# A change to a kernel

A Trainium2 kernel in Tile. Each change is traced through the code before it is run; then its result is given, and at the end why.

## The inputs

From the reference program:

~~~python
kernel_name = 'mk_adaln_d2_jaxref_r8_4d150e'
~~~

The reference program's inputs, by name, type and shape:

~~~text
L0_attn_x: float32 [4, 1024, 128]
L0_attn_qkv_w: float32 [384, 128]
L0_attn_out_w: float32 [128, 128]
L0_attn_out_b: float32 [128]
L0_ffn_router_w: float32 [8, 128]
L0_ffn_expert_w1: float32 [8, 512, 128]
L0_ffn_expert_b1: float32 [8, 512]
L0_ffn_expert_w2: float32 [8, 128, 512]
L0_ffn_expert_b2: float32 [8, 128]
L0_c: float32 [4, 128]
L0_wmod: float32 [128, 768]
L1_attn_in_proj_w: float32 [384, 128]
L1_attn_in_proj_b: float32 [384]
L1_attn_out_proj_w: float32 [128, 128]
L1_attn_out_proj_b: float32 [128]
L1_attn_Qp_w: float32 [64, 128]
L1_attn_Qp_b: float32 [64]
L1_attn_Kp_w: float32 [64, 128]
L1_attn_Kp_b: float32 [64]
L1_attn_Vp_w: float32 [128, 128]
L1_attn_Vp_b: float32 [128]
L1_attn_lam: float32 []
L1_attn_ff1_w: float32 [512, 128]
L1_attn_ff1_b: float32 [512]
L1_attn_ff2_w: float32 [128, 512]
L1_attn_ff2_b: float32 [128]
L1_attn_ln1_g: float32 [128]
L1_attn_ln1_b: float32 [128]
L1_attn_ln2_g: float32 [128]
L1_attn_ln2_b: float32 [128]
L1_ffn_Wr: float32 [128, 8]
L1_ffn_W1: float32 [8, 128, 512]
L1_ffn_b1: float32 [8, 512]
L1_ffn_W2: float32 [8, 512, 128]
L1_ffn_b2: float32 [8, 128]
L1_c: float32 [4, 128]
L1_wmod: float32 [128, 768]
~~~

## The kernel

This version passes the check below. Parts that the changes do not touch are left out, as marked.

~~~python
import math
from contextlib import ExitStack
import concourse.bass as bass
import concourse.tile as tile
from concourse import mybir
from concourse.masks import make_causal_mask, make_identity, make_upper_triangular
from concourse._compat import with_exitstack
F32 = mybir.dt.float32
AF = mybir.ActivationFunctionType
ALU = mybir.AluOpType
AX = mybir.AxisListType
PSUM = bass.MemoryType.PSUM
P = 128
B, T, C = 4, 1024, 128
NT = T // P
NH = T // 512
E, FF, NK = 8, 512, 4
H, DH, R = 16, 8, 64
G = 4
KK = int(T * 0.2)
# ... lines 21 to 27 left out
SEEK, AIM, DEV = 5, KK - 8, 0.8532
MID = float(T - (AIM + KK))
WIDE, STAY = 0.5, 0.85
ROWS = ["out_b", "vp_b", "ff2_b", "ln1_g", "ln1_b", "ln2_g", "ln2_b"]
@with_exitstack
def kernel_body(ctx: ExitStack, tc: tile.TileContext, a: dict, out: bass.AP):
    nc = tc.nc
    const = ctx.enter_context(tc.tile_pool(name="const", bufs=1))
    small = ctx.enter_context(tc.tile_pool(name="small", bufs=2))
# ... lines 37 to 95 left out
    place = const.tile([P, 4, 8], F32, name="place")
# ... lines 97 to 99 left out
    for l in range(2):
        base.append(const.tile([P, E], F32, name=f"base{l}"))
# ... lines 102 to 107 left out
    flags = const.tile([P, 2, B, NT], F32, name="flags")
# ... lines 109 to 122 left out
    with tc.tile_pool(name="mod", bufs=2) as mp, tc.tile_pool(
# ... lines 124 to 177 left out
    def normalized(dst, src, name):
        n = src.shape[1]
        st = small.tile([P, n, 6], F32, tag="ln_st", name=f"st_{name}")
        mv = small.tile([P, n, 2], F32, tag="ln_mv", name=f"mv_{name}")
# ... lines 182 to 187 left out
        rs = small.tile([P, n], F32, tag="ln_rs", name=f"rs_{name}")
# ... lines 189 to 196 left out
    def transposed(dst, src, ps, name, scale=None, shift=None):
        for h in range(NH):
            pt = ps.tile([P, 4, P], F32, tag="ms", name=f"pt_{name}{h}")
# ... lines 200 to 207 left out
    def route(l, b, hT, wgt, wgtT, pool, ps, places=None):
        pl = ps.tile([P, NT, E], F32, tag="ms", name=f"pl{l}{b}")
# ... lines 210 to 213 left out
        def new(tag, shape):
            return pool.tile(shape, F32, tag=tag, name=f"{tag}_{l}{b}")
# ... lines 216 to 224 left out
        ex = new("r_ex", [P, NT, E])
# ... lines 226 to 228 left out
        top = new("r_top", [P, NT, 8])
# ... lines 230 to 255 left out
            pp = ps.tile([P, NT, E], F32, tag="ms", name=f"pp{b}")
# ... lines 257 to 263 left out
        if places is not None:
# ... lines 265 to 273 left out
            at = new("r_at", [P, NT, 2])
# ... lines 275 to 277 left out
            nc.vector.tensor_tensor(lg, lg, wide(at[:, :, 0]), ALU.is_equal)
            nc.vector.tensor_tensor(lg, lg, wgt, ALU.mult)
            nc.vector.tensor_reduce(both[:, :, 0], lg, AX.X, ALU.add)
            nc.vector.tensor_reduce(both[:, :, 1], wgt, AX.X, ALU.add)
            nc.vector.tensor_tensor(both[:, :, 1], both[:, :, 1], both[:, :, 0], ALU.subtract)
            nc.vector.tensor_scalar(into, at, 1.0, None, ALU.subtract)
            nc.vector.tensor_scalar(
                outof, at, float(E * PLACES[l]), 1.0, ALU.min, ALU.subtract
            )
            if l == 0:
                nc.vector.tensor_reduce(flags[:, 1, b, :], full, AX.X, ALU.max)
            return
        for h in range(NH):
            pw = ps.tile([P, 4, P], F32, tag="ms", name=f"pw{l}{b}{h}")
# ... lines 292 to 296 left out
    def experts(l, w1, w2, act, run=""):
        with tc.tile_pool(name=f"ffn{l}{run}", bufs=2) as fp, tc.tile_pool(
            name=f"ffn_ps{l}{run}", bufs=2, space=PSUM
        ) as ps, tc.tile_pool(name=f"ffn_ps1{l}{run}", bufs=1, space=PSUM) as ps1:
            hTs, wgts, wgtTs = [], [], []
            for b in range(B):
                xn = fp.tile([P, NT, C], F32, tag="xn", name=f"xn{l}{b}")
                normalized(xn, x[:, b], f"f{l}{b}")
                hT = fp.tile([P, T], F32, tag="hT", bufs=B, name=f"hT{l}{b}")
                transposed(
                    hT, xn, ps, f"f{l}{b}",
                    scale=cols[l][:, 4, b : b + 1], shift=cols[l][:, 3, b : b + 1],
                )
                wgt = fp.tile([P, NT, E], F32, tag="wgt", bufs=B, name=f"wgt{l}{b}")
                wgtT = fp.tile([E, T], F32, tag="wgtT", bufs=B, name=f"wgtT{l}{b}")
                route(l, b, hT, wgt, wgtT, fp, ps)
                hTs.append(hT)
                wgts.append(wgt)
                wgtTs.append(wgtT)
            def up(b, h, e):
                hid = fp.tile([P, NK, 512], F32, tag="hid", bufs=3, name=f"hid{l}{b}{h}{e}")
                for k in range(NK):
# ... lines 319 to 323 left out
                    nc.scalar.activation(
                        hid[:, k, :], ph, act, bias=b1[l][:, e * NK + k : e * NK + k + 1]
                    )
                return hid
            def down(b, h, e, hid, acc):
                py = ps.tile([P, 4, C], F32, tag="py", name=f"py{l}{b}{h}{e}")
# ... lines 330 to 335 left out
                for i in range(4):
                    nc.vector.scalar_tensor_tensor(
                        acc[:, i, :], py[:, i, :], wgts[b][:, 4 * h + i, e : e + 1],
                        acc[:, i, :], ALU.mult, ALU.add,
# ... lines 340 to 361 left out
            for b in range(B):
                for h in range(NH):
# ... lines 364 to 373 left out
    def empty(l):
        for b in range(B):
            n = E * PLACES[l] * C // (P * 256)
            nc.sync.dma_start(
                out=sent[l][b].rearrange("(p n r) c -> p n (r c)", p=P, n=n),
                in_=zero.unsqueeze(1).to_broadcast([P, n, 256]),
            )
    def dispatched(l, b, fp, ps):
# ... lines 382 to 385 left out
        transposed(
            hT, xn, ps, f"f{l}{b}",
            scale=cols[l][:, 4, b : b + 1], shift=cols[l][:, 3, b : b + 1],
# ... lines 389 to 391 left out
        into = fp.tile([P, NT, 2], mybir.dt.int32, tag="into", name=f"into{l}{b}")
        outof = fp.tile([P, NT, 2], mybir.dt.int32, tag="outof", bufs=3, name=f"outof{l}{b}")
# ... lines 394 to 408 left out
    def worked(l, b, w1, w2, b2r, act, fp, ps):
# ... lines 410 to 412 left out
        def up(e):
# ... lines 414 to 418 left out
            pt = ps.tile([P, m, p], F32, tag="ms", name=f"ptg{l}{b}{e}")
# ... lines 420 to 422 left out
            nc.vector.tensor_scalar(
                hs, pt.rearrange("c m p -> c (m p)"), cols[l][:, 4, b : b + 1],
                cols[l][:, 3, b : b + 1], ALU.mult, ALU.add,
            )
            hid = fp.tile([P, NK, n], F32, tag="hid", name=f"hid{l}{b}{e}")
            for k in range(NK):
# ... lines 429 to 432 left out
                nc.scalar.activation(
                    hid[:, k, :], ph, act, bias=b1[l][:, e * NK + k : e * NK + k + 1]
                )
            hid_of[e] = hid
        def down(e):
            hid = hid_of.pop(e)
            py = ps.tile([P, m, C], F32, tag="ms", name=f"py{l}{b}{e}")
# ... lines 440 to 446 left out
            nc.vector.tensor_tensor(y[:p], py[:p], rows_of(b2r[:, e, :], m)[:p], ALU.add)
# ... lines 448 to 458 left out
    def gathered(l, b, fp):
        outof, both = told[l, b]
        for h in range(NH):
            acc = fp.tile([P, 4, C], F32, tag="acc", name=f"acc{l}{b}{h}")
            for i in range(4):
                ys = [fp.tile([P, C], F32, tag="ys", bufs=8, name=f"ys{l}{b}{h}{i}{k}") for k in range(2)]
                for k, y in enumerate(ys):
# ... lines 466 to 476 left out
                nc.vector.scalar_tensor_tensor(
                    acc[:, i, :], ys[1], both[:, 4 * h + i, 1:2], acc[:, i, :],
                    ALU.mult, ALU.add,
# ... lines 480 to 491 left out
    def run(*parts):
        for part in parts:
            for _ in part:
                pass
    def placed(l, act):
        with tc.tile_pool(name=f"w{l}", bufs=1) as wpool, tc.tile_pool(
            name=f"f{l}", bufs=2
        ) as fp, tc.tile_pool(name=f"f{l}_ps", bufs=4, space=PSUM) as ps:
            w1, w2 = expert_weights(l, wpool)
            b2r = wpool.tile([P, E, C], F32, name=f"b2r{l}")
            nc.scalar.dma_start(
                out=b2r,
                in_=a[f"b2_{l}"].rearrange("(o e) c -> o e c", o=1).to_broadcast([P, E, C]),
            )
            run(dispatched(l, 0, fp, ps))
            for b in range(B):
                if b + 1 < B:
# ... lines 509 to 512 left out
            run(gathered(l, B - 1, fp))
    empty(0)
    empty(1)
    with tc.tile_pool(name="a0", bufs=2) as ap, tc.tile_pool(
        name="a0_big", bufs=2, space=PSUM
    ) as psb, tc.tile_pool(name="a0_ps", bufs=2, space=PSUM) as ps:
        scale = 1.0 / math.sqrt(C)
        for b in range(B):
# ... lines 521 to 523 left out
            transposed(
                hT, xn, ps, f"a0{b}", scale=cols[0][:, 1, b : b + 1], shift=cols[0][:, 0, b : b + 1]
# ... lines 526 to 528 left out
            for s, dst in ((0, qT), (1, kT)):
                for h in range(NH):
                    cs = slice(h * 512, (h + 1) * 512)
                    pq = ps.tile([P, 512], F32, tag="ms", name="pq")
# ... lines 533 to 535 left out
                    nc.vector.tensor_copy(dst[:, cs], pq)
            v = ap.tile([P, NT, C], F32, name="v")
            for h in range(NH):
                pv = ps.tile([P, 4, C], F32, tag="ms", name="pv")
# ... lines 540 to 546 left out
            def scores(qt):
# ... lines 548 to 556 left out
                nm = small.tile([P, 1], F32, name="nm0")
                nc.vector.tensor_reduce(nm, pscr[:, :n], AX.X, ALU.max, negate=True)
                nms = small.tile([P, 1], F32, name="nms0")
                nc.vector.tensor_scalar_mul(nms, nm, scale)
                pr = ap.tile([P, T], F32, name="pr")
                z = small.tile([P, 1], F32, name="z0")
                nc.scalar.activation(
                    pr[:, :n], pscr[:, :n], AF.Exp, bias=nms, scale=scale, accum_out=z
                )
                rz = small.tile([P, 1], F32, name="rz0")
                nc.vector.reciprocal(rz, z)
                return qt, pr, rz
            def attend(qt, pr, rz):
# ... lines 570 to 579 left out
                pa = ps.tile([P, P], F32, tag="ms", name="pa")
# ... lines 581 to 586 left out
                po = ps.tile([P, C], F32, tag="ms", name="po")
                nc.tensor.matmul(po, lhsT=aT, rhs=out_w, start=True, stop=True)
                o = ap.tile([P, C], F32, name="o0")
                nc.vector.scalar_tensor_tensor(o, po, rz, row["out_b"], ALU.mult, ALU.add)
# ... lines 591 to 599 left out
    before = tc.dram_tile([B, P, NT * C], F32, name="before")
    for b in range(B):
        nc.sync.dma_start(out=before[b], in_=x[:, b].rearrange("p i c -> p (i c)"))
    placed(0, AF.Gelu)
    def attention(general):
        with tc.tile_pool(name=f"a1{general}", bufs=1) as ap, tc.tile_pool(
            name=f"a1w{general}", bufs=2
        ) as wp, tc.tile_pool(name=f"a1_big{general}", bufs=2, space=PSUM) as psb, tc.tile_pool(
            name=f"a1_st{general}", bufs=2, space=PSUM
        ) as pst, tc.tile_pool(name=f"a1_ps{general}", bufs=1, space=PSUM) as ps:
            rscale = 1.0 / math.sqrt(R)
            v_first = [ap.tile([P, H, 32], F32, name=f"v_first{i}") for i in range(2)]
            v_more = [ap.tile([P, NT - 1, H, DH + 1], F32, name=f"v_more{i}") for i in range(2)]
            sVs = [ap.tile([P, NT, C + 1], F32, name=f"sV{i}") for i in range(2)]
            nmw = [ap.tile([P, 4, 4, 32], F32, name=f"nmw{i}") for i in range(2)]
            for i in range(2):
                nc.gpsimd.memset(nmw[i], 0.0)
                nc.gpsimd.memset(v_first[i], 0.0)
                nc.gpsimd.memset(v_first[i][:, :, DH : DH + 1], 1.0)
                nc.gpsimd.memset(v_more[i][:, :, :, DH : DH + 1], 1.0)
# ... lines 620 to 624 left out
            st = {}
            def normal(dst, src, name):
                mv = small.tile([P, NT, 2], F32, tag=f"mv_{name[:2]}", name=f"mv_{name}")
                bn = small.tile([P, NT, 6], F32, tag=f"st_{name[:2]}", name=f"st_{name}")
                for i in range(NT):
                    nc.vector.bn_stats(bn[:, i, :], src[:, i, :])
                for i in range(NT):
                    nc.vector.bn_aggr(mv[:, i, :], bn[:, i, :])
                rs = small.tile([P, NT], F32, tag=f"rs_{name[:2]}", name=f"rs_{name}")
# ... lines 634 to 645 stand in the diff
                    for k in range(4):
                        nc.tensor.transpose(pt[:, k, :], src[:, 4 * h + k, :], ident)
                    nc.scalar.copy(dst[:, half(h)], pt.rearrange("p k t -> p (k t)"))
                    yield
            def project(b, g):
                hT = st[b]["hT"]
                qg = wp.tile([P, T], F32, tag="qg", name="qg")
                kg = wp.tile([P, T], F32, tag="kg", name="kg")
                for s, dst in ((0, qg), (1, kg)):
                    for h in range(NH):
                        pq = ps.tile([P, 512], F32, tag="ms", name="pqg")
# ... lines 657 to 659 left out
                        nc.scalar.activation(
                            dst[:, half(h)], pq, AF.Identity, bias=in_b[:, s, g : g + 1],
                            scale=1.0 if s else hscale,
                        )
                        yield
                st[b]["qk", g] = qg, kg
            def begin(b):
                o = st[b] = {}
                if b >= 2:
                    hurry(ends[b - 2])
                h_ = o["h_"] = ap.tile([P, NT, C], F32, tag="h_", bufs=2, name="h_")
                yield from normal(h_, x[:, b], f"a1{b}")
# ... lines 672 to 675 left out
                if b:
                    hurry(projects[b - 1, G - 1])
                hT = o["hT"] = ap.tile([P, T], F32, tag="hT1", name="hT1")
                yield from turned(hT, h_)
                for h in range(NH):
                    pv = ps.tile([P, 4, C], F32, tag="ms", name="pvh")
# ... lines 682 to 686 left out
                    pv = pv.rearrange("p k (n d) -> p k n d", d=DH)
                    vb = v_b[:, :, :DH].unsqueeze(1)
                    if h == 0:
                        nc.vector.tensor_tensor(
                            v_first[b % 2][:, :, :DH], pv[:, 0], v_b[:, :, :DH], ALU.add
                        )
                        nc.vector.tensor_tensor(
                            v_more[b % 2][:, :3, :, :DH], pv[:, 1:],
                            vb.to_broadcast([P, 3, H, DH]), ALU.add,
                        )
                    else:
                        nc.vector.tensor_tensor(
                            v_more[b % 2][:, 3:, :, :DH], pv,
                            vb.to_broadcast([P, 4, H, DH]), ALU.add,
# ... lines 701 to 707 stand in the diff
                    for h in range(NH):
                        pq = ps.tile([P, 512], F32, tag="ms", name="pq1")
                        nc.tensor.matmul(pq[:R], lhsT=w, rhs=hT[:, half(h)], start=True, stop=True)
                        nc.scalar.activation(dst[:, half(h)], pq[:R], AF.Identity, bias=bias)
                        yield
                for h in range(NH):
                    pv = ps.tile([P, 4, C], F32, tag="ms", name="pv1")
                    for k in range(4):
                        t0 = (4 * h + k) * P
                        nc.tensor.matmul(
                            pv[:, k, :], lhsT=hT[:, t0 : t0 + P], rhs=vp_w, start=True, stop=True
                        )
                    nc.vector.tensor_tensor(
                        sVs[b % 2][:, fours(h), :C], pv, rows_of(row["vp_b"], 4), ALU.add
# ... lines 722 to 727 stand in the diff
                hT, sQ = o["hT"], o["sQ"]
                pn = ps.tile([P, NT, R], F32, tag="ms", name="pkn")
                for i in range(NT):
                    nc.tensor.matmul(
# ... lines 732 to 738 stand in the diff
                nc.scalar.copy(kn[:, :, :R], pn)
                yield
                pg = ps.tile([R, R + 1], F32, tag="ms", name="pg")
                for i in range(NT):
                    nc.tensor.matmul(
                        pg, lhsT=kn[:, i, :R], rhs=kn[:, i, :], start=(i == 0),
                        stop=(i == NT - 1),
                    )
                gram = small.tile([R, R + 1], F32, name="gram", bufs=1)
                nc.vector.tensor_scalar_mul(gram, pg, 1.0 / T)
                kb = small.tile([R, 2], F32, name="kb", bufs=1)
# ... lines 750 to 756 stand in the diff
                        pu[:R], lhsT=gram[:, :R], rhs=sQ[:, half(h)], start=True, stop=True
                    )
                    nc.vector.tensor_tensor(prod[:, half(h)], pu[:R], sQ[:, half(h)], ALU.mult)
                    yield
                pe = ps.tile([P, NT, 3], F32, tag="ms", name="pe")
                for i in range(NT):
                    cs = slice(i * P, (i + 1) * P)
                    nc.tensor.matmul(
                        pe[:, i, 0:1], lhsT=prod[:, cs], rhs=ones[:R, 0:1], start=True, stop=True
# ... lines 766 to 769 left out
                mo = small.tile([P, NT, 3], F32, name="mo", bufs=1)
                nc.vector.tensor_copy(mo, pe)
                sd = small.tile([P, NT], F32, name="sd", bufs=1)
                nc.vector.tensor_tensor(sd, mo[:, :, 1], mo[:, :, 1], ALU.mult)
                nc.vector.tensor_tensor(sd, mo[:, :, 0], sd, ALU.subtract)
# ... lines 775 to 777 left out
                guess = o["guess"] = small.tile([P, NT, 3], F32, name="guess", bufs=2)
                nc.vector.scalar_tensor_tensor(
                    guess[:, :, 0], sd, DEV, mo[:, :, 2], ALU.mult, ALU.add
                )
                for k, w in ((1, -WIDE), (2, WIDE)):
                    nc.vector.tensor_scalar(
                        guess[:, :, k], sd, w * rscale, 1.0, ALU.mult, ALU.add
                    )
                yield
            def looked_at(b, qt, ex, z):
                o = st[b]
                pk = psb.tile([P, T], F32, tag="big", name="pk")
                for h in range(NH):
                    nc.tensor.matmul(
                        pk[:, half(h)], lhsT=o["sQ"][:, qt * P : (qt + 1) * P],
                        rhs=o["sK"][:, half(h)], start=True, stop=True,
                    )
                nm = small.tile([P, 1], F32, name="nm1")
                nc.vector.tensor_reduce(nm, pk, AX.X, ALU.max, negate=True)
                nms = small.tile([P, 1], F32, name="nms1")
                nc.vector.tensor_scalar_mul(nms, nm, rscale)
# ... lines 799 to 807 stand in the diff
                    pt = ps.tile([P, 4, P], F32, tag="ms", name="ptk")
                    for k in range(4):
                        cs = slice((4 * h + k) * P, (4 * h + k + 1) * P)
                        nc.tensor.transpose(pt[:, k, :], ex[:, cs], ident)
                    nc.scalar.copy(exT[:, fours(h), :], pt)
                    yield
                po = ps.tile([P, C + 1], F32, tag="ms", name="po1")
                for k in range(NT):
                    nc.tensor.matmul(
# ... lines 817 to 822 stand in the diff
                nc.vector.tensor_mul(ro, ro, osig)
# ... lines 824 to 830 stand in the diff
                    looked_at(b, qt, ex, z)
                    if qt == NT - 1:
                        st[b]["seen"] = True
                    lf = rest_tile("lf")
                    nc.gpsimd.memset(lf[:, T:], -1.0)
                    yield
                    for done_ in range(0, KK, 8):
                        src = lf[:, :T] if done_ else ex
                        top = small.tile([P, 8], F32, name="top")
                        nc.vector.max(top, src)
                        n = min(8, KK - done_)
                        if n == 8:
                            nc.vector.match_replace(lf[:, :T], top, src, 0.0)
                        else:
                            nc.vector.memset(top[:, n:], -1.0)
                            nc.vector.match_replace(lf, top, lf, 0.0)
# ... lines 847 to 863 stand in the diff
                    nc.scalar.activation(
                        now[:, i, 0:1], guess[:, qt, 0:1], AF.Exp, bias=nms, scale=rscale
                    )
                    yield
                if four == NT // 4 - 1:
                    st[b]["seen"] = True
                fs = slice(4 * four, 4 * four + 4)
                for t, k, n in ((low, 1, MID - WIDE * 574.0), (high, 2, MID + WIDE * 574.0)):
                    nc.vector.tensor_tensor(
                        t[:, :, 0], now[:, :, 0], guess[:, fs, k], ALU.mult
                    )
# ... lines 875 to 954 stand in the diff
            def hurry(part):
                for _ in part:
                    pass
            def need(b, g):
                if ("qk", g) not in st[b]:
                    hurry(projects[b, g])
                return st[b]["qk", g]
            def shifted(b, g, h, mx):
                nw = nmw[(2 * g + h) % 2]
                nc.vector.tensor_reduce(nw[:, :, :, DH], mx, AX.X, ALU.max, negate=True)
                yield
                pt = ps.tile([P, 4, P], F32, tag="ms", name="ptm")
# ... lines 967 to 970 left out
                qa = wp.tile([P, 512], F32, name="qa")
                nc.vector.tensor_tensor(
                    qa, pt.rearrange("p q t -> p (q t)"), need(b, g)[0][:, half(h)], ALU.add
# ... lines 974 to 976 left out
            def maxima(b, g, h):
                if g == 0:
                    hurry(begins[b])
                qg, kg = need(b, g)
                mx = small.tile([P, 4, 4, 2], F32, name="mxh")
                for q in range(4):
                    t0 = (4 * h + q) * P
                    for kh in range(2):
                        for j0 in (2, 0):
# ... lines 986 to 992 left out
                            nc.vector.tensor_reduce(
                                mx[:, q, j0 : j0 + 2, kh], pm, AX.X, ALU.max
                            )
                            if (q, kh, j0) == (3, 1, 0):
                                shifts[b, g, h] = shifted(b, g, h, mx)
                                urgent.append(shifts[b, g, h])
                            yield
            def weighed(b, g, h, k, j):
                js = slice(32 * j, 32 * j + 32)
                pw = pst.tile([P, 512], F32, tag="st", name="pw")
                nc.tensor.matmul(
                    pw, lhsT=st[b]["qk", g][1][js, k * P : (k + 1) * P],
# ... lines 1005 to 1007 left out
            def values(b, g, h, k):
# ... lines 1009 to 1012 left out
                for j in range(4):
                    if k:
                        v = v_more[b % 2][:, k - 1, 4 * g + j, :]
                        to = pav[32 * j : 32 * j + DH + 1, :]
                    else:
                        v = v_first[b % 2][:, 4 * g + j, :]
                        to = pav[32 * j : 32 * j + 32, :]
                    nc.tensor.matmul(
                        to, lhsT=v, rhs=pr[:, j, :], start=(k == 0), stop=(k == NT - 1)
                    )
                if k == NT - 1:
                    raw = wp.tile([P, 512], F32, name="raw")
                    nc.scalar.copy(raw, pavs.pop((b, g, h)))
# ... lines 1026 to 1032 stand in the diff
                pr = pr.rearrange("p q (j d) -> p q j d", d=32)
                rden = small.tile([P, 4, 4, 1], F32, name="rden")
                nc.vector.reciprocal(rden, pr[:, :, :, DH : DH + 1])
                nc.vector.tensor_tensor(
                    st[b]["cn"][:, fours(h), g], pr[:, :, :, :DH],
                    rden.to_broadcast([P, 4, 4, DH]), ALU.mult,
                )
                yield
            def end(b):
                o = st[b]
                h_, sp = o["h_"], o["sp"]
                cn = o["cn"].rearrange("p i g j d -> p i (g j d)")
                nc.gpsimd.tensor_add(h_, h_, rows_of(o_b))
                nc.gpsimd.tensor_add(sp, sp, h_)
                ctxT = ap.tile([P, T], F32, tag="x1T", name="ctxT")
                yield from turned(ctxT, cn)
                for h in range(NH):
                    pdn = ps.tile([P, 4, C], F32, tag="ms", name="pdn")
# ... lines 1051 to 1056 left out
                    ss = sp[:, fours(h), :]
                    nc.vector.scalar_tensor_tensor(ss, pdn, sig, ss, ALU.mult, ALU.add)
                    yield
                x1 = h_
                yield from normal(x1, sp, f"l1{b}")
# ... lines 1062 to 1065 left out
                x1T = ap.tile([P, T], F32, tag="x1T", name="x1T")
                yield from turned(x1T, x1)
                nc.gpsimd.tensor_add(x1, x1, rows_of(row["ff2_b"]))
                for q in range(4):
                    hid = wp.tile([P, NK, 256], F32, name="hid1", bufs=1)
                    for k0 in range(0, NK, 2):
                        ph = ps.tile([P, 2, 256], F32, tag="ms", name="ph1")
                        for k in range(2):
                            nc.tensor.matmul(
                                ph[:, k, :], lhsT=ff1_w[:, (k0 + k) * P : (k0 + k + 1) * P],
                                rhs=x1T[:, q * 256 : (q + 1) * 256], start=True, stop=True,
                            )
                        for k in range(2):
                            nc.scalar.activation(
                                hid[:, k0 + k, :], ph[:, k, :], AF.Relu,
                                bias=ff1_b[:, k0 + k : k0 + k + 1],
                            )
                        yield
                    pf = ps.tile([P, 2, C], F32, tag="ms", name="pf")
# ... lines 1085 to 1090 left out
                    xs = x1[:, 2 * q : 2 * q + 2, :]
                    nc.vector.tensor_tensor(xs, pf, xs, ALU.add)
                    yield
                yield from normal(sp, x1, f"l2{b}")
                for t in (row["ln2_g"], row["ln2_b"], brow[1][:, b, 0, :]):
                    op = nc.gpsimd.tensor_add if t is row["ln2_b"] else nc.gpsimd.tensor_mul
                    op(sp, sp, rows_of(t))
# ... lines 1098 to 1119 stand in the diff
                    hurry(shifts[b, g, h])
                prs[b, g, h, k] = wp.tile([P, 4, 512], F32, name="prT")
                weighed(b, g, h, k, 0)
                weighed(b, g, h, k, 1)
                next(ahead, None)
# ... lines 1125 to 1131 stand in the diff
                    if next(urgent[0], 0) == 0:
                        urgent.pop(0)
                        if urgent and next(urgent[0], 0) == 0:
                            urgent.pop(0)
                elif g + 1 < G and 2 <= at % 16 <= 6:
                    next(projects[b, g + 1], None)
                weighed(b, g, h, k, 2)
                weighed(b, g, h, k, 3)
                next(ahead, None)
                if b:
                    next(ends[b - 1], None)
                if at >= 36 and b + 1 < B:
                    next(begins[b + 1], None)
                    if at < 48 and at % 2:
# ... lines 1146 to 1161 stand in the diff
    attention(0)
    placed(1, AF.Relu)
    again = const.tile([1, 1], mybir.dt.int32, name="again")
    with tc.tile_pool(name="fl", bufs=1) as fp, tc.tile_pool(
        name="fl_ps", bufs=1, space=PSUM
    ) as ps:
        worst = fp.tile([P, 1], F32, name="worst")
        nc.vector.tensor_reduce(worst, flags, AX.XYZ, ALU.max)
# ... lines 1170 to 1172 left out
        nc.vector.tensor_scalar(again, pf, 0.5, None, ALU.is_gt)
    with tc.If(nc.values_load(again, min_val=0, max_val=1) > 0):
        for b in range(B):
            nc.sync.dma_start(out=x[:, b].rearrange("p i c -> p (i c)"), in_=before[b])
        with tc.tile_pool(name="w0g", bufs=1) as wpool:
# ... lines 1178 to 1180 left out
        with tc.tile_pool(name="w1g", bufs=1) as wpool:
            w1, w2 = expert_weights(1, wpool)
            experts(1, w1, w2, AF.Relu, "g")
def _laid_out(i):
    import numpy as np
    f = {k: np.asarray(v) for k, v in i.items()}
    def heads(w):
        w = w.reshape(G, 4, DH, *w.shape[1:])
        p = np.zeros((G, 4, 32, *w.shape[3:]), w.dtype)
        p[:, :, :DH] = w
        return p.reshape(G, P, *w.shape[3:])
    in_w, in_b = f["L1_attn_in_proj_w"], f["L1_attn_in_proj_b"]
    bq, bk, bv = (heads(in_b[s * C : (s + 1) * C]) for s in range(3))
    bv.reshape(G, 4, 32)[:, :, DH] = 1.0
    o_w = heads(f["L1_attn_out_proj_w"].T)
    o_w[0, DH] = f["L1_attn_out_proj_b"]
    g = {
        "x": f["L0_attn_x"].reshape(B * T, C),
# ... lines 1199 to 1213 left out
        "v_b": bv.reshape(1, G * P),
        "o_w": o_w.transpose(1, 0, 2),
        "qp_w": f["L1_attn_Qp_w"].T,
        "qp_b": f["L1_attn_Qp_b"].reshape(R, 1),
        "kp_w": f["L1_attn_Kp_w"].T,
        "kp_b": f["L1_attn_Kp_b"].reshape(R, 1),
# ... lines 1220 to 1233 left out
def kernel(**inputs):
    import concourse.bacc as _bacc
    import concourse.tile as _tile
    from concourse import mybir as _mybir
    from concourse.bass_utils import run_bass_kernel_spmd as _run
    nc = _bacc.Bacc("TRN2", target_bir_lowering=False, num_devices=1)
    arrays, args = {}, {}
    for name, v in _laid_out(inputs).items():
        arrays[f"in_{name}_dram"] = v
        args[name] = nc.dram_tensor(
            f"in_{name}_dram", v.shape, _mybir.dt.from_np(v.dtype), kind="ExternalInput"
        ).ap()
    out = nc.dram_tensor("out_0_dram", (B * T, C), F32, kind="ExternalOutput").ap()
# ... lines 1247 to 1249 left out
    return r.results[0]["out_0_dram"].reshape(B, T, C)
~~~

## The check

Each version is built for the chip and then run in the instruction-level simulator with its race detector on. The run must end, and the outputs must be finite and agree with the reference within bounds. A version can fail by a data race, a semaphore race, a deadlock, NaN or inf, wrong values, a read of memory that it has not written, or a refusal by the build. The simulator fills memory that was never written with NaN and refuses most reads of bytes that still belong to an earlier tile. Tile gives a tile its slot at its first write; tiles of one tag take their slots in the order in which the code first writes them, while other ready work may be reordered; a deadlock over slots is found when the kernel is built.

## Change 1, to the kernel above

~~~diff
--- before.py
+++ after.py
@@ -634,12 +634,15 @@
                 nc.vector.tensor_scalar_add(rs, mv[:, :, 1], EPS)
                 nc.gpsimd.tensor_tensor(rs, rs, mhalf, ALU.pow)
                 yield
+                nb = small.tile([P, NT], F32, tag=f"nb_{name[:2]}", name=f"nb_{name}")
+                nc.vector.scalar_tensor_tensor(nb, mv[:, :, 0], -1.0, rs, ALU.mult, ALU.mult)
                 for i in range(NT):
-                    nc.vector.tensor_scalar(
-                        dst[:, i, :], src[:, i, :], mv[:, i, 0:1], rs[:, i : i + 1],
-                        ALU.subtract, ALU.mult,
-                    )
-                yield
+                    nc.scalar.activation(
+                        dst[:, i, :], src[:, i, :], AF.Identity, bias=nb[:, i : i + 1],
+                        scale=rs[:, i : i + 1],
+                    )
+                    if i % 4 == 3:
+                        yield
             def turned(dst, src):
                 for h in range(NH):
                     pt = ps.tile([P, 4, P], F32, tag="ms", name="pt1")
@@ -701,7 +704,7 @@
                         )
                     yield
                 while b and "seen" not in st[b - 1]:
-                    next(tops[b - 1])
+                    next(tops[b - 1, len(parts) - 1])
                 sQ = o["sQ"] = ap.tile([R, T], F32, tag="sQ", name="sQ")
                 sK = o["sK"] = ap.tile([R, T], F32, tag="sK", name="sK")
                 for w, bias, dst in ((qp_w, qp_b, sQ), (kp_w, kp_b, sK)):
@@ -722,6 +725,8 @@
                     )
                     yield
                 if not general:
+                    if b >= 2:
+                        hurry(ends[b - 2])
                     yield from guessed(b)
             def guessed(b):
                 o = st[b]
@@ -732,7 +737,7 @@
                         pn[:, i, :], lhsT=hT[:, i * P : (i + 1) * P], rhs=kp_w,
                         start=True, stop=True,
                     )
-                kn = wp.tile([P, T], F32, tag="gs", bufs=1, name="kn")[
+                kn = ap.tile([P, T], F32, tag="x1T", name="kn")[
                     :, : NT * (R + 1)
                 ].rearrange("p (i r) -> p i r", r=R + 1)
                 nc.gpsimd.memset(kn[:, :, R:], 1.0)
@@ -750,7 +755,7 @@
                 nc.vector.tensor_copy(kb[:, 0:1], gram[:, R:])
                 nc.vector.tensor_tensor(kb[:, 1:2], gram[:, R:], kp_b, ALU.add)
                 yield
-                prod = wp.tile([P, T], F32, tag="gs", bufs=1, name="prod")[:R]
+                prod = ap.tile([P, T], F32, tag="x1T", name="prod")[:R]
                 for h in range(NH):
                     pu = ps.tile([P, 512], F32, tag="ms", name="pu")
                     nc.tensor.matmul(
@@ -799,9 +804,9 @@
                 nc.scalar.activation(ex, pk, AF.Exp, bias=nms, scale=rscale, accum_out=z)
                 return nms
             def row_tile(name, **kw):
-                return wp.tile([P, T], F32, tag="exq", bufs=4, name=name)
+                return wp.tile([P, T], F32, tag="exq", bufs=8, name=name)
             def rest_tile(name):
-                return wp.tile([P, T + 8], F32, tag="lfq", bufs=4, name=name)
+                return wp.tile([P, T + 8], F32, tag="lfq", name=name)
             def ended(b, qt, ex, z):
                 exT = wp.tile([P, NT, P], F32, name="exT", bufs=1)
                 for h in range(NH):
@@ -817,6 +822,10 @@
                         po, lhsT=exT[:, k, :], rhs=sVs[b % 2][:, k, :],
                         start=(k == 0), stop=(k == NT - 1),
                     )
+                if "sp" not in st[b]:
+                    if b:
+                        hurry(ends[b - 1])
+                    st[b]["sp"] = ap.tile([P, NT, C], F32, tag="sp", name="sp")
                 ro = small.tile([P, 1], F32, name="ro1")
                 nc.vector.scalar_tensor_tensor(ro, z, 1e-9, po[:, C:], ALU.mult, ALU.add)
                 nc.vector.reciprocal(ro, ro)
@@ -824,7 +833,6 @@
                 nc.vector.tensor_scalar_mul(st[b]["sp"][:, qt, :], po[:, :C], ro)
                 yield
             def every(b):
-                st[b]["sp"] = ap.tile([P, NT, C], F32, tag="sp", bufs=2, name="sp")
                 for qt in range(NT):
                     ex = row_tile("ex")
                     z = small.tile([P, 1], F32, name="z1")
@@ -847,17 +855,15 @@
                         yield
                     nc.vector.tensor_tensor(ex, ex, lf[:, :T], ALU.subtract)
                     yield from ended(b, qt, ex, z)
-            def quick(b):
-                st[b]["sp"] = ap.tile([P, NT, C], F32, tag="sp", bufs=2, name="sp")
-                for four in range(NT // 4):
-                    yield from looked(b, four)
             def looked(b, four):
+                def new(name, shape, dt=F32):
+                    return small.tile(shape, dt, tag=f"{name}{four}", name=name)
                 guess = st[b]["guess"]
                 exs = [row_tile("exq") for _ in range(4)]
-                z = small.tile([P, 4], F32, name="zq")
-                now = small.tile([P, 4, 3], F32, name="now")
-                ends = small.tile([P, 2, 4, 3], F32, name="ends")
-                low, high = ends[:, 0], ends[:, 1]
+                z = new("zq", [P, 4])
+                now = new("now", [P, 4, 3])
+                ends_ = new("ends", [P, 2, 4, 3])
+                low, high = ends_[:, 0], ends_[:, 1]
                 for i, ex in enumerate(exs):
                     qt = 4 * four + i
                     nms = looked_at(b, qt, ex, z[:, i : i + 1])
@@ -875,80 +881,84 @@
                     nc.vector.memset(t[:, :, 1:3], n)
                 for step in range(SEEK):
                     for i, ex in enumerate(exs):
-                        junk = rest_tile("junk")[:, :T]
+                        junk = wp.tile([P, T], mybir.dt.bfloat16, name="junk", bufs=1)
                         nc.scalar.activation(
                             junk, ex, AF.Sign, bias=now[:, i, 0:1], scale=-1.0,
                             accum_out=now[:, i, 1:2],
                         )
-                        if i % 2:
-                            yield
+                        yield
                     nc.vector.tensor_copy(now[:, :, 2], now[:, :, 1])
                     if step:
                         nc.vector.tensor_scalar(
-                            ends[:, :, :, 2], ends[:, :, :, 2], STAY, MID * (1.0 - STAY),
+                            ends_[:, :, :, 2], ends_[:, :, :, 2], STAY, MID * (1.0 - STAY),
                             ALU.mult, ALU.add,
                         )
                     count = now[:, :, 1:2].to_broadcast([P, 4, 3])
                     for t, op in ((low, ALU.is_le), (high, ALU.is_gt)):
-                        side_ = small.tile([P, 4, 3], mybir.dt.int32, name="side_")
+                        side_ = new("side_", [P, 4, 3], mybir.dt.int32)
                         nc.vector.tensor_scalar(side_, count, MID, None, op)
                         nc.vector.copy_predicated(t, side_, now)
                     if step < SEEK - 1:
-                        gap = small.tile([P, 4, 3], F32, name="gap")
+                        gap = new("gap", [P, 4, 3])
                         nc.vector.tensor_tensor(gap, low, high, ALU.subtract)
-                        rg = small.tile([P, 4], F32, name="rg")
+                        rg = new("rg", [P, 4])
                         nc.vector.reciprocal(rg, gap[:, :, 2])
                         nc.vector.scalar_tensor_tensor(
                             rg, low[:, :, 2], MID, rg, ALU.subtract, ALU.mult
                         )
                         nc.vector.tensor_tensor(rg, rg, gap[:, :, 0], ALU.mult)
-                        now = small.tile([P, 4, 3], F32, name="now")
+                        now = new("now", [P, 4, 3])
                         nc.vector.tensor_tensor(now[:, :, 0], low[:, :, 0], rg, ALU.subtract)
                     yield
-                side_ = small.tile([P, 4, 3], mybir.dt.int32, name="side_")
+                side_ = new("side_", [P, 4, 3], mybir.dt.int32)
                 nc.vector.tensor_scalar(
                     side_, low[:, :, 1:2].to_broadcast([P, 4, 3]), float(T - 2 * KK) - 0.5,
                     None, ALU.is_gt,
                 )
                 nc.vector.copy_predicated(high, side_, low)
-                best = small.tile([P, 4, 8], F32, name="best")
-                lfs = []
-                for i, ex in enumerate(exs):
-                    lf = rest_tile("lfq")
-                    nc.gpsimd.memset(lf[:, T:], -1.0)
+                for two in range(0, 4, 2):
+                    end_ = high[:, two : two + 2]
+                    best = new("best", [P, 2, 8])
+                    lfs = []
+                    for i in range(2):
+                        lf = rest_tile("lfq")
+                        nc.gpsimd.memset(lf[:, T:], -1.0)
+                        ex = exs[two + i]
+                        nc.vector.scalar_tensor_tensor(
+                            lf[:, :T], ex, end_[:, i, 0:1], ex, ALU.is_le, ALU.mult
+                        )
+                        nc.vector.max(best[:, i, :], lf[:, :T])
+                        lfs.append(lf)
+                        yield
+                    pick = new("pick", [P, 2, 8])
+                    nc.vector.tensor_tensor(
+                        pick, best, end_[:, :, 0:1].to_broadcast([P, 2, 8]), ALU.is_equal
+                    )
+                    same = new("same", [P, 2])
+                    nc.vector.tensor_reduce(same, pick, AX.X, ALU.add)
+                    more = new("more", [P, 2, 1])
+                    nc.vector.tensor_tensor(more[:, :, 0], end_[:, :, 1], same, ALU.add)
+                    nc.vector.tensor_scalar(more, more, 0.5, KK - 0.5 * T, ALU.mult, ALU.add)
+                    bad = new("bad", [P, 2])
+                    nc.vector.tensor_scalar(bad, more[:, :, 0], 4.0, None, ALU.subtract)
+                    nc.vector.tensor_tensor(bad, bad, bad, ALU.mult)
+                    nc.vector.tensor_scalar(bad, bad, 16.5, None, ALU.is_gt)
                     nc.vector.scalar_tensor_tensor(
-                        lf[:, :T], ex, high[:, i, 0:1], ex, ALU.is_le, ALU.mult
-                    )
-                    nc.vector.max(best[:, i, :], lf[:, :T])
-                    lfs.append(lf)
-                    yield
-                pick = small.tile([P, 4, 8], F32, name="pick")
-                nc.vector.tensor_tensor(
-                    pick, best, high[:, :, 0:1].to_broadcast([P, 4, 8]), ALU.is_equal
-                )
-                same = small.tile([P, 4], F32, name="same")
-                nc.vector.tensor_reduce(same, pick, AX.X, ALU.add)
-                more = small.tile([P, 4, 1], F32, name="more")
-                nc.vector.tensor_tensor(more[:, :, 0], high[:, :, 1], same, ALU.add)
-                nc.vector.tensor_scalar(more, more, 0.5, KK - 0.5 * T, ALU.mult, ALU.add)
-                bad = small.tile([P, 4], F32, name="bad")
-                nc.vector.tensor_scalar(bad, more[:, :, 0], 4.0, None, ALU.subtract)
-                nc.vector.tensor_tensor(bad, bad, bad, ALU.mult)
-                nc.vector.tensor_scalar(bad, bad, 16.5, None, ALU.is_gt)
-                nc.vector.scalar_tensor_tensor(
-                    flags[:, 0, b, fs], same, 7.5, bad, ALU.is_gt, ALU.max
-                )
-                taken = small.tile([P, 4, 8], mybir.dt.int32, name="taken")
-                nc.vector.tensor_tensor(
-                    taken, place, more.to_broadcast([P, 4, 8]), ALU.is_lt
-                )
-                top = small.tile([P, 4, 8], F32, name="topq")
-                nc.vector.memset(top, -1.0)
-                nc.vector.copy_predicated(top, taken, best)
-                for i, (ex, lf) in enumerate(zip(exs, lfs)):
-                    nc.vector.match_replace(lf, top[:, i, :], lf, 0.0)
-                    nc.gpsimd.tensor_tensor(ex, ex, lf[:, :T], ALU.subtract)
-                    yield
+                        flags[:, 0, b, 4 * four + two : 4 * four + two + 2], same, 7.5, bad,
+                        ALU.is_gt, ALU.max,
+                    )
+                    taken = new("taken", [P, 2, 8], mybir.dt.int32)
+                    nc.vector.tensor_tensor(
+                        taken, place[:, :2], more.to_broadcast([P, 2, 8]), ALU.is_lt
+                    )
+                    top = new("topq", [P, 2, 8])
+                    nc.vector.memset(top, -1.0)
+                    nc.vector.copy_predicated(top, taken, best)
+                    for i in range(2):
+                        ex, lf = exs[two + i], lfs[i]
+                        nc.vector.match_replace(lf, top[:, i, :], lf, 0.0)
+                        nc.gpsimd.tensor_tensor(ex, ex, lf[:, :T], ALU.subtract)
+                        yield
                 for i, ex in enumerate(exs):
                     yield from ended(b, 4 * four + i, ex, z[:, i : i + 1])
             urgent = []
@@ -1026,7 +1036,7 @@
                     urgent.append(divided(b, g, h, raw))
             def divided(b, g, h, raw):
                 if (g, h) == (0, 0):
-                    st[b]["cn"] = ap.tile([P, NT, G, 4, DH], F32, tag="cn", bufs=2, name="cn")
+                    st[b]["cn"] = ap.tile([P, NT, G, 4, DH], F32, tag="cn", name="cn")
                 pr = ps.tile([P, 4, P], F32, tag="ms", name="pr")
                 for q in range(4):
                     nc.tensor.transpose(pr[:, q, :], raw[:, q * P : (q + 1) * P], ident)
@@ -1098,22 +1108,28 @@
                     yield
                 nc.gpsimd.tensor_add(x[:, b], x[:, b], sp)
                 yield
+            units = [(b, g, h) for b in range(B) for g in range(G) for h in range(NH)]
+            steps = [(*u, k) for u in units for k in range(NT)]
+            per = len(steps) // B
             begins = {b: begin(b) for b in range(B)}
             ends = {b: end(b) for b in range(B)}
             projects = {(b, g): project(b, g) for b in range(B) for g in range(G)}
-            tops = {b: every(b) if general else quick(b) for b in range(B)}
+            if general:
+                parts = [(every, NT * 32, 0, per)]
+            else:
+                parts = [(looked, 49, 0, 42), (looked, 49, 22, per)]
+            tops = {}
+            for b in range(B):
+                for f, (part, _, _, _) in enumerate(parts):
+                    tops[b, f] = part(b) if general else part(b, f)
             qas, prs, pavs, shifts = {}, {}, {}, {}
-            units = [(b, g, h) for b in range(B) for g in range(G) for h in range(NH)]
-            steps = [(*u, k) for u in units for k in range(NT)]
-            per = len(steps) // B
             ahead = (x for u in units for x in maxima(*u))
             hurry(begins[0])
             for n in range(20):
                 next(ahead)
                 while urgent:
                     hurry(urgent.pop(0))
-            top_pace = (NT * 32 if general else 78) / (per - 1)
-            owed = 0.0
+            owed = [0.0] * len(parts)
             for n, (b, g, h, k) in enumerate(steps):
                 at = n % per
                 if (b, g, h) not in qas:
@@ -1125,7 +1141,8 @@
                 if n:
                     values(*steps[n - 1])
                 if at == 0 and n:
-                    hurry(tops[b - 1])
+                    for f in range(len(parts)):
+                        hurry(tops[b - 1, f])
                     while urgent:
                         hurry(urgent.pop(0))
                 if urgent:
@@ -1146,16 +1163,17 @@
                         next(begins[b + 1], None)
                 if 49 <= at <= 53 and b + 1 < B:
                     next(projects[b + 1, 0], None)
-                owed += top_pace
-                while owed >= 1.0:
-                    owed -= 1.0
-                    next(tops[b], None)
-                if at == per - 1:
-                    owed = 0.0
-                    if b:
-                        hurry(ends[b - 1])
+                for f, (_, pauses, first, last) in enumerate(parts):
+                    if at == 0:
+                        owed[f] = 0.0
+                    if at >= first:
+                        owed[f] += pauses / (last - first - 1)
+                    while owed[f] >= 1.0:
+                        owed[f] -= 1.0
+                        next(tops[b, f], None)
             values(*steps[-1])
-            hurry(tops[B - 1])
+            for f in range(len(parts)):
+                hurry(tops[B - 1, f])
             while urgent:
                 hurry(urgent.pop(0))
             hurry(ends[B - 1])
~~~

### Trace

1. Hunks in order.
- `normal`: new small tile `nb` (tags nb_a1, nb_l1, nb_l2). The apply loop moves from VectorE to `nc.scalar.activation`, with two yields in place of one.
- `begin`: the "seen" loop advances `tops[b - 1, len(parts) - 1]`. There is an extra `hurry(ends[b - 2])` before `guessed`.
- `guessed`: `kn` and `prod` move from wp tag "gs" to ap tag "x1T", which `ctxT` and `x1T` also use.
- `exq` goes 4→8 slots; `lfq` goes 4→2 (wp default).
- `ended`: allocates `sp` (one slot) lazily, after `po`'s matmuls, with `hurry(ends[b - 1])` first.
- `quick` goes. `looked` gets tags per `four`, bf16 `junk`, and lf work in pairs.
- `cn` goes 2→1 slots.
- Driver: two parts per b, (0,42) and (22,64), 49 pauses each. The hurry of `ends[b-1]` at the last step is gone.

2. `normal`. `nb` = mean·(-1)·rs, and the activation gives src·rs − mean·rs, equal to the old (src − mean)·rs up to rounding. The Trainium skill's ScalarE page lets scale and bias be `[128,1]` pointer operands, so `rs[:, i:i+1]` and `nb[:, i:i+1]` are legal. `rs` is written by the gpsimd `pow` before `nb` reads it; Tile orders that cross-engine pair. `mv` is still live. The calls printed have dst different from src.

3. Pauses of `looked`: 4 looks, 5·(4+1)=25 in the search, 2·(2+2)=8 in the pairs, 4·3=12 in `ended`. That makes 49, matching the constant. Pace is 49/41=1.195 for both parts. Part 0 has owed 42·1.195=50.2 by at=41, so it is drained there. Part 1 starts at 22 and drains at 63. At at=0 of the next b both are hurried before `tops[b]` moves.

4. `lfq` has two slots. Could two parts each hold one lf and wait for a second? Each pair needs both lfs, because `pick` reads `best` of both. Interleaved pairs would therefore lock. Part 0 makes lfs in resumes 30 to 37, at about at=25 to 30. Part 1 makes its own from at=22+25=47 on. The only out-of-turn advance is `while b and "seen" not in st[b - 1]`, which for `looked` stops one resume past the looks, before any lf. The hurries at at=0 and at the end run part 0 to exhaustion first. There is no overlap. In `every` one lf is live at a time.

5. `exq`: part 0 takes four slots and part 1 four. The next b's part 0 takes slots whose last reads (the `exT` transposes) stand earlier in code. `exT` with one slot: part 0's `ended` spans at=31 to 41 and part 1's first starts at about at=53. These are disjoint.

6. The sharp place is `ended`. `po` is a "ms" tile of `ps`, `bufs=1`, already written when `hurry(ends[b - 1])` runs. `end` itself writes ms tiles (`pdn`, `ph1`, `pf`). If `end(b-1)` still had such work, its ms tile would wait for `po`. `po`'s last reader writes `sp`, whose one slot waits for `end(b-1)`'s `nc.gpsimd.tensor_add(x[:, b], x[:, b], sp)`. That is a cycle, so the question is whether `end(b-1)` is already exhausted.
- Yields printed in `end`: `turned` 2, pdn 2, `normal` 3, `turned` 2, four q of 3 = 12, `normal` 3, row loop 3, last 1. Sum 28.
- Lines 1062–1065 are left out. They may hold a few more, for instance 2 for a gain-and-bias loop.
- `next(ends[b - 1], None)` runs once per step from at=0, after `hurry(tops[...])`.
- Part 0's first `po` is resume 40: 37 yields, then two transposes' yields. (at+1)·1.195 ≥ 40 first holds at at=33 (40.6; at=32 gives 39.4).
- The tops loop stands after the ends call in a step, so `end(b-1)` has had 34 resumes. Its last work falls in resume 28, or 30 with two unseen yields.

The hurry finds nothing left. Margin is four to six steps, and this closes on the printed pace. For b=3 the arithmetic is the same, since it does not lean on `begin`.

7. `sp` for later rows: part 1's `ended` finds "sp" in `st[b]`. `end(b)` reads `o["sp"]` only from at=0 of b+1, after both parts are hurried, so all eight row blocks are written.

8. `cn` with one slot. `divided(b,0,0)` is queued by `values` of k=7, called at at=8. `end(b-1)` reads `cn` in `turned(ctxT, cn)`, resumes 1 and 2, at at=0 and 1. The old tile's readers all come earlier and need nothing from the new `cn`.

9. Tag "x1T". `guessed(b+1)` is preceded by `hurry(ends[b - 1])` in b+1's terms, so `x1T` of that end is past its readers. `end(b)` starts at at=0 of b+1. Must `guessed(b+1)` be over by then? `maxima` has 16 yields per unit, 128 per b, two taken per step with a lead of 20, so `hurry(begins[b+1])` falls near at=54 of b. It is over. `kn` needs 8·65=520 of 1024 columns. Its last read, the `pg` matmul, precedes `prod`. The memset writes column R and the copy writes :R before `pg`.

10. `sQ`/`sK` with one slot, overwritten by `begin(b+1)`. "seen" now speaks only for part 1's looks. Part 0's four looks end by about at=4, while `begin(b+1)` starts at 36. Part 1 has passed its looks by about at=26. Both sets of readers come first. `projects[b+1, 0]` at at=49 follows 20 resumes of `begin`; one more yield in `normal` does not push `hT` past that.

11. Names: the old local `ends` is renamed `ends_`; `ended` and `begin` resolve the dict. `parts` is bound before `hurry(begins[0])`. No generator reenters itself: `end` calls only `normal` and `turned` on the printed lines.

12. Search operands. `junk` as bf16 is never read; `accum_out` stays in F32 `now`, and the skill says the accumulator adds fp32 results. `end_` is [P,2,3], its broadcast [P,2,8], the flags slice [P,2], `more` [P,2,1]; all agree. `place[:, :2]` needs the same ramp in each of its two groups; its fill lies in left-out lines, but the comparison is a per-row rank against a per-row count. The two loops write flags columns 0..7, all eight. `now` has its three columns written before `copy_predicated` reads them.

13. Space: exq +16 KiB, lfq −8, gs −4, junk +2, sp −4, cn −4; net about −2 KiB, with small tags adding roughly 0.7 KiB before padding. The total cannot be formed.

14. Forecast: no fault found. The riskiest access is the `hurry(ends[b - 1])` held over `po`; it is closed by `next(ends[b - 1], None)` once per step against `(looked, 49, 0, 42)`. A remaining risk is a deadlock there if left-out lines of `end` add many yields. A pass is expected.

Verdict before the run: it passes the check (chance of passing: 83 in 100).

### Result

The version deadlocked.

~~~text
DeadlockException: Deadlock detected!
Tile h__25091 (needed by I-25175, InstActivation from kernel.py::640) is waiting for a slot of tag 'h_' (without tag= or offset=, a tile's tag is its name) of pool 'a11' (bufs=2); all of that tag's slots are held by h__20246, h__22042.
Tile pt1_23687 (needed by I-23688, InstMatmult from kernel.py::650) is waiting for a slot of tag 'ms' of pool 'a1_ps1' (bufs=1); all of that tag's slots are held by po1_23676.
Tile sp_23819 (needed by I-23824, InstTensorScalarPtr from kernel.py::833) is waiting for a slot of tag 'sp' (without tag= or offset=, a tile's tag is its name) of pool 'a11' (bufs=1); all of that tag's slots are held by sp_20770.
Tile lf_25193 (needed by I-25194, InstMemset from kernel.py::843) is waiting for a slot of tag 'lfq' of pool 'a1w1' (bufs=2); all of that tag's slots are held by lf_24496, lf_24808.
If the tiles on a line above must be live at the same time, raise bufs= for their tag or give some of them another tag.
  line 1265, in kernel: with _tile.TileContext(nc) as tc:
~~~

## Trying a fix

Pool `a11` belongs to `attention(1)`, where `every` runs. Step 6 named the cycle but closed it only with the pace of `(looked, 49, 0, 42)`. In `every` one look and 26 extraction yields precede `ended`, so the first `po` stands in resume 30. The pace 256/63 reaches 30 at at=7, when `end(b-1)` has had only 8 of at least 28 resumes. The added `hurry(ends[b - 1])` then emits `pt1_23687` (line 650) behind `po1_23676` in the one `ms` slot. `po1` is released by the write of `sp_23819` (line 833), which waits for `sp_20770`, still used by that `end`. The waits for `h_` and `lfq` follow. The repair must put the hurry where no `ms` tile is open: before `po`, which keeps the single `sp` slot.

~~~diff
--- before.py
+++ after.py
@@ -817,14 +817,14 @@
                     nc.scalar.copy(exT[:, fours(h), :], pt)
                     yield
-                po = ps.tile([P, C + 1], F32, tag="ms", name="po1")
-                for k in range(NT):
-                    nc.tensor.matmul(
-                        po, lhsT=exT[:, k, :], rhs=sVs[b % 2][:, k, :],
-                        start=(k == 0), stop=(k == NT - 1),
-                    )
                 if "sp" not in st[b]:
                     if b:
                         hurry(ends[b - 1])
                     st[b]["sp"] = ap.tile([P, NT, C], F32, tag="sp", name="sp")
+                po = ps.tile([P, C + 1], F32, tag="ms", name="po1")
+                for k in range(NT):
+                    nc.tensor.matmul(
+                        po, lhsT=exT[:, k, :], rhs=sVs[b % 2][:, k, :],
+                        start=(k == 0), stop=(k == NT - 1),
+                    )
                 ro = small.tile([P, 1], F32, name="ro1")
                 nc.vector.scalar_tensor_tensor(ro, z, 1e-9, po[:, C:], ALU.mult, ALU.add)
~~~

All remaining `ms` tiles of `end(b-1)` now stand before `po`, and its last use of the old `sp` stands before the new first write, so neither wait can close a cycle. `exT` stays live through the hurry, but `end` takes no `exT` slot. No tile grows, so the space total is unchanged. `cn` is read in resumes 1 and 2, before its successor. A second fault hidden in the general branch or in values remains possible. Chance of passing: 88 in 100.

The patched version passed the check.

The pass confirms the diagnosis: the one move clears the wait, and the `h_` and `lfq` waits go with it; the patched version was not run on a chip. It cures the fault for the check. In code order, `po` and its eight matmuls now stand behind the remaining work of `end(b-1)`; the single `sp` slot and the rest of the change stay. The printed lines show no other place to mend.

## Why change 1 failed

The deciding rule is that tiles of one tag are first written in code order, so a tile must not be held open in a one-slot tag while later code that needs the same slot has to finish before the tile can be released. It comes from the stated check. Before the change `sp` had `bufs=2` and `ended` called no `hurry`, so the readers of `po` waited for nothing that stood behind `po` in its own tag.

On a chip. The build stops while the instructions are being ordered, so no program exists and nothing reaches a chip.

The trace in hindsight. Step 6 named the exact cycle and then closed it with the pace of `(looked, 49, 0, 42)` alone: "Part 0's first `po` is resume 40". `ended` is also called by `every`; `parts = [(every, NT * 32, 0, per)]` was printed, and so were `attention(general)` and its two values of `parts`. For `looked` the count stands: 34 resumes against 28 printed ones. For `every`, "The hurry finds nothing left" is false, because at least 20 resumes of `end(b-1)` remain.

Step 3 likewise computed only the 49-pause paces, and step 10 argued its resume counts for the `looked` case, although step 4 did mention `every`. Step 14's "closed by `next(ends[b - 1], None)` once per step" is therefore false for the general run. Its remaining risk was tied to left-out lines of `end`, and the deadlock needs none of them. For the wait between `po` and `sp`, the patched version no longer rests on either pace, since the hurry comes before `po`.

To carry over. When a change makes a shared generator force another one to finish while a single-slot tile is held, either move the forced finish before that tile or count the resumes for every caller and mode of that generator, not only for the newly written one.
